# State-space scan beside a capacity-limited top-two mixture of experts

A Trainium2 kernel in raw Bass, and a series of changes to it. Each change is traced through the code, then its result is given.

The prologue normalises and transposes the tokens, routes each one to two experts, and runs 18 projections that feed gating (`z`) and a four-tap convolution (`xbc`). Then `STEPS` steps each pair one expert with one 128-token chunk of the scan. `fc1`, from fp16-split weights and gathered slot rows, and `fc2` run the expert, while `chunk_inputs`, `chunk_state`, `chunk_y` and `out_proj` run the chunk. PE writes eight PSUM banks that are reused across roles, ACT and DVE evacuate them, Pool stages chunks and scatters rows, and SP loads weights and slots. Each engine has its own hand-written queue, and counting semaphores alone order the queues; `pe.sem_inc(hid_ready, NB1)` and `pe.sem_inc(fc2_read, CH)` credit the banks that start out free.

## The inputs

The reference program's inputs, by name, type and shape:

~~~text
L0_attn_u: float32 [4, 256, 256]
L0_attn_W_in: float32 [1156, 256]
L0_attn_W_conv: float32 [640, 1, 4]
L0_attn_b_conv: float32 [640]
L0_attn_dt_bias: float32 [4]
L0_attn_A_log: float32 [4]
L0_attn_D: float32 [4]
L0_attn_norm_w: float32 [512]
L0_attn_W_out: float32 [256, 512]
L0_ffn_wg: float32 [256, 8]
L0_ffn_fc1_w: float32 [8, 256, 1024]
L0_ffn_fc1_b: float32 [8, 1024]
L0_ffn_fc2_w: float32 [8, 1024, 256]
L0_ffn_fc2_b: float32 [8, 256]
~~~

## The kernel

This version passes the check below. Parts that the changes do not touch are left out, as marked.

~~~python
from contextlib import ExitStack
import concourse.bass as bass
from concourse import mybir
F32 = mybir.dt.float32
BF16 = mybir.dt.bfloat16
I32 = mybir.dt.int32
U32 = mybir.dt.uint32
F16 = mybir.dt.float16
ALU = mybir.AluOpType
ACT = mybir.ActivationFunctionType
AX_X = mybir.AxisListType.X
P = 128
TAPS = 4
EPS = 1e-5
XN_SCALE = 1024.0
EXP1 = float(1 << 23)
DROPPED = float(1 << 20)
def layer(nc, x, w_in_t, w_small, head_params, channel_params, w_out_t,
          fc1_w, fc1_b, fc2_w, fc2_b, out):
    TOKENS, DM = x.shape
    KD = DM // P
    TILES = TOKENS // P
    HEADS = head_params.shape[1] // 3
    DI = w_out_t.shape[0]
    HT = DI // P
    STATE = (w_in_t.shape[1] - 2 * DI - HEADS) // 2
    EXPERTS, _, HIDDEN = fc1_w.shape
    FT = HIDDEN // P
    CHOICES = 2
    CAP = CHOICES * TOKENS // EXPERTS
    SLOTS = EXPERTS * CAP
    CH = CAP // P
    REC = DM + 2
    PARTS = 2
    SPAN = 512
    SPANS = TOKENS // SPAN
    TPS = SPAN // P
    SEQ = 256
    NSMALL = HEADS + EXPERTS
    CTILES = HT + 1
    assert HT == HEADS and STATE == 64 and CH == 2 and KD == 2
    slots_dram = nc.dram_tensor("expert_slots", [SLOTS, REC], F32).ap()
    moe_dram = nc.dram_tensor("moe_rows", [TOKENS, DM], F32).ap()
    with ExitStack() as ctx:
        def sb(name, shape, dt=F32):
            return ctx.enter_context(nc.sbuf_tensor(name, shape, dt))
        def sem(name):
            return ctx.enter_context(nc.semaphore(name))
        bank = [ctx.enter_context(nc.psum_tensor(f"bank{i}", [P, 512], F32)) for i in range(8)]
# ... lines 50 to 103 left out
        gsum = sb("gsum", [P, P])
        s_out = sb("s_out", [P, TILES, DM + 1])
        rms = sb("rms", [P, 4, TILES])
        w1 = sb("w1", [P, 2, KD, HIDDEN])
        w2 = sb("w2", [P, 2, FT, DM])
        b1 = sb("b1", [P, 2, FT])
        b2 = sb("b2", [P, 2, DM])
        slots = sb("slots", [P, 2, CH, REC])
        slots_t = sb("slots_t", [P, 2, PARTS, KD, CAP], F16)
        hid = sb("hid", [P, FT, CAP])
        w1s = sb("w1s", [P, 2, PARTS, KD, HIDDEN], F16)
        squares = sb("squares", [P, 2])
        scales = sb("scales", [P, 2, 3])
        eo = sb("eo", [P, 2, CH, DM])
        gate = sb("gate", [P, 2, CH])
        row_t = sb("row_t", [P, CH])
        row_i = sb("row_i", [P, 2, CH], I32)
        moe = w1[:, :, :, :].rearrange("p u k f -> p u (k f)").rearrange("p u (t c) -> p u t c", c=DM)
        xn = hid[:, :, :].rearrange("p f s -> p (f s)").rearrange("p (t c) -> p t c", c=DM)
        halves = [[rec[:, 0, t, 0:DM].bitcast(F16)[:, part * DM:(part + 1) * DM] for part in range(PARTS)]
                  for t in range(TILES)]
        x_loaded = [sem(f"x_loaded{i}") for i in range(2)]
# ... lines 126 to 215 left out
        moe_v = moe_dram.rearrange("(t p) d -> p t d", p=P)
        slots_v = slots_dram.rearrange("(e h p) r -> e p h r", p=P, h=CH)
        win_v = w_in_t.rearrange("(k p) c -> p k c", p=P)
        w1_v = fc1_w.rearrange("e (k p) f -> e p k f", p=P)
        w2_v = fc2_w.rearrange("e (f p) d -> e p f d", p=P)
        HALF = TILES // 2
        STEPS = EXPERTS
# ... lines 223 to 225 left out
        def d_skip(h):
            return heads[:, 2 * HEADS + h:2 * HEADS + h + 1]
        def tap(c, j):
            return chan[:, c * TAPS + j:c * TAPS + j + 1]
        def conv_bias(c):
            return chan[:, CTILES * TAPS + c:CTILES * TAPS + c + 1]
        def norm_w(h):
            return chan[:, CTILES * TAPS + CTILES + h:CTILES * TAPS + CTILES + h + 1]
        Z = [("z", m, n) for n in range(SPANS) for m in range(HT)]
        X = [("xbc", m, n) for n in range(SPANS) for m in [HT] + list(range(HT))]
        PROJ = Z[0:5] + X[0:8] + Z[5:7] + X[8:10]+Z[7:]
        PROJ_BANKS = [0, 1, 4, 5, 6, 7]
        NPB = len(PROJ_BANKS)
        WARM_UP = 14
        DECAY_AT = 6
        PLACES_AT = 5
        XBC = [(i, m, n) for i, (kind, m, n) in enumerate(PROJ) if kind == "xbc"]
        TRANSPOSED, FC1_BANKS, FC2_BANKS, SEG, CB_THEN_Y, OUT_THEN_STATE = 0, [1, 2], [3, 4], 5, 6, 7
        NB1 = len(FC1_BANKS)
        FIRST_SUM = bank[3][:, TILES * NSMALL:TILES * NSMALL + 1]
        PRODUCTS = [(0, 0), (0, 1), (1, 0)]
        def col0(kind, m):
            return m * P if kind == "z" else DI + m * P
        def convolved(c, n):
            return next(j for j, (_, m, nn) in enumerate(XBC) if (m, nn) == (c, n)) + 1
        block = ctx.enter_context(nc.Block())
        @block.sync
        def _(sp):
# ... lines 254 to 259 left out
            def load_w1(e, u):
                sp.dma_start(w1[:, u, :, :], w1_v[e:e + 1].rearrange("e p k f -> (e p) k f")
                             ).then_inc(w_loaded[0][u], 16)
            load_w1(0, 0)
            sp.wait_ge(zeros_ready, 1)
            for i in range(SLOTS // (4 * P)):
                dst = slots_dram[i * 4 * P:(i + 1) * 4 * P, :].rearrange("(p r) c -> p (r c)", p=P)
                sp.dma_start(dst, zeros[:, :]).then_inc(dram_cleared, 16)
            for i in range(TOKENS // (4 * P)):
                dst = moe_dram[i * 4 * P:(i + 1) * 4 * P, :].rearrange("(p r) c -> p (r c)", p=P)
                sp.dma_start(dst, zeros[:, 0:4 * DM]).then_inc(dram_cleared, 16)
            sp.dma_start(wout[:, :, :], w_out_t.rearrange("(h p) d -> p h d", p=P)).then_inc(wout_loaded, 16)
            def load_weights(e, u):
                sp.dma_start(w2[:, u, :, :], w2_v[e:e + 1].rearrange("e p f d -> (e p) f d")
                             ).then_inc(w_loaded[1][u], 16)
                sp.dma_start(b1[:, u, :], fc1_b[e:e + 1].rearrange("e p f -> (e p) f")
                             ).then_inc(bias_loaded[u], 16)
                sp.dma_start(b2[:, u, :], fc2_b[e:e + 1].to_broadcast([P, DM])
                             ).then_inc(bias_loaded[u], 16)
            def load_slots(e, u):
                sp.dma_start(slots[:, u, :, :], slots_v[e:e + 1].rearrange("e p h r -> (e p) h r")
                             ).then_inc(slots_loaded[u], 16)
            load_w1(1, 1)
            for _ in range(1):
                sp.wait_ge(low_ready, TILES)
                sp.dma_start(rec[:, 1, :, 0:DM], rec[:, 0, :, 0:DM]).then_inc(rec_copied, 16)
            load_weights(0, 0)
            load_weights(1, 1)
# ... lines 288 to 291 left out
            for e in range(STEPS - 2):
# ... lines 293 to 296 left out
                load_slots(e + 2, e % 2)
                sp.wait_ge(fc2_psum, (e + 1) * CH)
                sp.wait_ge(fc2_read, CH + (e + 1) * CH)
                load_weights(e + 2, e % 2)
            for u in range(2):
# ... lines 302 to 312 left out
        def _(pool):
            done = [0]
            def step(ins):
                done[0] += 1
                return ins.then_inc(pool_steps, 1)
            nc.gpsimd.memset(zeros[:, :], 0.0).then_inc(zeros_ready, 1)
            step(nc.gpsimd.memset(ident[:, :], 0.0))
            step(nc.gpsimd.memset(ident16[:, :], 0.0))
# ... lines 321 to 337 left out
            nc.gpsimd.affine_select(out=upto[:, :], in_=upto[:, :], compare_op=ALU.is_ge, fill=0.0,
                                    base=0, pattern=[[1, P]], channel_multiplier=-1).then_inc(masks_ready, 1)
            nc.gpsimd.memset(ones[:, :], 1.0).then_inc(masks_ready, 1)
            for k in range(CHOICES):
                nc.gpsimd.iota(rec[:, k, :, DM + 1], pattern=[[P, TILES]], base=1,
                               channel_multiplier=1, allow_small_or_imprecise_dtypes=True
                               ).then_inc(rec_numbered, 1)
            for t in range(TILES):
                pool.wait_ge(xn_ready[t % 2], t // 2 + 1)
                nc.gpsimd.tensor_scalar(halves[t][0], xn[:, t, :], XN_SCALE, None, ALU.mult).then_inc(high_ready, 1)
            pool.wait_ge(rec_numbered, CHOICES)
            pool.wait_ge(low_ready, TILES)
# ... lines 350 to 360 left out
            def stage(n):
                now = slice(n * P, (n + 1) * P)
                if n % TPS == 0:
                    pool.wait_ge(conv_read, (n // TPS + 1) * CTILES)
                if n >= 1:
                    pool.wait_ge(last_in_psum, n)
                nc.gpsimd.tensor_copy(x_chunk[:, :, :], xc[:, :, now]).then_inc(chunk_staged, 1)
                nc.gpsimd.tensor_copy(bc_chunk[:, :], bc[:, now]).then_inc(chunk_staged, 1)
                nc.gpsimd.tensor_tensor(
                    a_upto[:, :, :], a_dt[:, n, :].unsqueeze(2).to_broadcast([P, HEADS, P]),
                    upto[:, :].unsqueeze(1).to_broadcast([P, HEADS, P]), ALU.mult).then_inc(a_upto_ready, 1)
# ... lines 372 to 378 left out
            for e in range(STEPS):
# ... lines 380 to 382 left out
                for h in range(CH):
                    pool.wait_ge(eo_ready, e * CH + h + 1)
                    nc.gpsimd.indirect_dma_start(
                        out=moe_dram,
# ... lines 387 to 393 left out
        def _(act):
# ... lines 395 to 397 left out
            def act_transposed(t):
                act.wait_ge(xn_t_psum, t + 1)
                nc.scalar.copy(xn_t[:, :, t * P:(t + 1) * P],
                               bank[t % 2][:, 0:KD * P].rearrange("p (k c) -> p k c", k=KD)).then_inc(xn_t_ready, 1)
# ... lines 402 to 412 left out
            nc.scalar.activation(a_exp[:, :], a_log, ACT.Exp).then_inc(exp_out_ready, 1)
            act.wait_ge(exp_in_ready, 1)
            nc.scalar.activation(ex[:, :, :], lg[:, :, :], ACT.Exp).then_inc(exp_out_ready, 1)
            act.wait_ge(exp_in_ready, 2)
            nc.scalar.activation(dtw[:, 2, :, :], dtw[:, 1, :, :], ACT.Exp).then_inc(exp_out_ready, 1)
            def act_squares(e, pair, u, first=False):
                act.wait_ge(w_loaded[0][u], (pair + 1) * 16)
                if not first:
                    act.wait_ge(squares_psum, e)
                nc.scalar.activation(w1s[:, u, 0, :, :], w1[:, u, :, :], ACT.Square, accum_out=squares[:, 0:1]
                                     ).then_inc(squares_ready, 1)
            def act_high(e, u):
                act.wait_ge(scale_ready, e * 2 + 2)
                act.wait_ge(squares_ready, e + 1)
                nc.scalar.activation(w1s[:, u, 0, :, :], w1[:, u, :, :], ACT.Copy, scale=scales[:, u, 1:2]
                                     ).then_inc(w1_high, 1)
            def conv_silu(j):
                _, m, n = XBC[j]
                act.wait_ge(conv_ready, j + 1)
                dst = bc[:, n * SPAN:(n + 1) * SPAN] if m == HT else xc[:, m, n * SPAN:(n + 1) * SPAN]
                nc.scalar.activation(dst, conv[:, j % 4, :], ACT.Silu, bias=conv_bias(m)).then_inc(conv_read, 1)
                if m == HT:
                    act.wait_ge(conv_read, j + 1)
                    act.dma_start(c_low[:, n * SPAN:(n + 1) * SPAN], bc[STATE:2 * STATE, n * SPAN:(n + 1) * SPAN]
                                  ).then_inc(c_moved[n], 16)
            act_squares(0, 0, 0, first=True)
            j = 0
            for i, (kind, m, n) in enumerate(PROJ):
                if i == 2:
                    act_high(0, 0)
                if i == PLACES_AT + 4:
                    act.wait_ge(decay_psum, 1)
                    nc.scalar.activation(decay[:, :, :], bank[2][:, 0:TILES * HEADS].rearrange("p (t h) -> p t h", h=HEADS),
                                         ACT.Exp).then_inc(decay_ready, 1)
                src = bank[PROJ_BANKS[i % NPB]]
                if kind == "z":
                    act.wait_ge(proj_psum, i + 1)
                    nc.scalar.activation(zs[:, m, n * SPAN:(n + 1) * SPAN], src[:, :], ACT.Silu).then_inc(z_ready, 1)
                else:
# ... lines 452 to 454 left out
                    act.wait_ge(proj_psum, i + 1)
                    nc.scalar.activation(conv[:, j % 4, :], src[:, :], ACT.Copy, scale=tap(m, TAPS - 1)
                                         ).then_inc(tap_ready, 1)
                    j += 1
            for j in range(len(XBC) - 4, len(XBC)):
                conv_silu(j)
            def act_step(n, pair, u, first=False, last=False):
                act.wait_ge(bias_loaded[u], (pair + 1) * 32)
                for f in range(FT):
                    act.wait_ge(fc1_psum, n * FT + f + 1)
                    nc.scalar.activation(hid[:, f, :], bank[FC1_BANKS[f % NB1]][:, 0:CAP], ACT.Gelu,
                                         bias=b1[:, u, f:f + 1], scale=scales[:, u, 2:3]).then_inc(hid_ready, 1)
                    if f == 2 and not first:
                        act_square(n - 1)
                if not last:
                    act_squares(n + 1, pair + u, 1 - u)
                if not first:
                    act_store(n - 1)
                act.wait_ge(seg_psum, n + 1)
                nc.scalar.activation(mix[:, :, :], bank[SEG][:, :].rearrange("p (h l) -> p h l", h=HEADS),
                                     ACT.Exp).then_inc(seg_ready, 1)
                act.wait_ge(last_in_psum, n + 1)
                low = bank[OUT_THEN_STATE][0:STATE, :].rearrange("p (h l) -> p h l", h=HEADS)
                if u == 0:
                    nc.scalar.copy(b_tok[:, :], bank[OUT_THEN_STATE][:, 0:STATE]).then_inc(b_tok_ready, 1)
                    act_high(n + 1, 1 - u)
                    act.wait_ge(state_psum, pair + 1)
                    nc.scalar.copy(state[:, :, :], low).then_inc(state_ready, 1)
                else:
                    nc.scalar.activation(c_dec[:, :, :], low, ACT.Exp).then_inc(cexp_ready, 1)
                    if not last:
                        act_high(n + 1, 1 - u)
            def act_square(n):
                act.wait_ge(g_ready, n + 1)
                nc.scalar.square(gsq[:, :, :], g[:, :, :]).then_inc(gsq_ready, 1)
            def act_store(n):
                act.wait_ge(s_psum, n + 1)
                nc.scalar.copy(s_out[:, bass.ds(n, 1), :].rearrange("p a c -> p (a c)"),
                               bank[OUT_THEN_STATE][:, 0:DM + 1]).then_inc(s_ready, 1)
            act_step(0, 0, 0, first=True)
            with act.Fori(0, STEPS // 2 - 1) as i:
                act_step(i * 2 + 1, i, 1)
# ... lines 497 to 505 left out
        def _(dve):
            chained = [0]
            def link(ins):
                chained[0] += 1
                ins.then_inc(dve_steps, 1)
                dve.wait_ge(dve_steps, chained[0])
            def step(ins):
                chained[0] += 1
                ins.then_inc(dve_steps, 1)
            V = nc.vector
            def stats(i):
                dve.wait_ge(x_loaded[i], 16)
                for t in range(i * HALF, (i + 1) * HALF):
                    step(V.bn_stats(bn[:, t, :], x_sb[:, t, :]))
                dve.wait_ge(dve_steps, chained[0])
                for t in range(i * HALF, (i + 1) * HALF):
                    step(V.bn_aggr(mv[:, t, :], bn[:, t, :]))
                dve.wait_ge(dve_steps, chained[0])
                half = slice(i * HALF, (i + 1) * HALF)
                V.tensor_scalar(stat[:, 9, half], mv[:, half, 1], EPS, None, ALU.add).then_inc(var_ready, 1)
            def normalise(i):
                half = slice(i * HALF, (i + 1) * HALF)
                dve.wait_ge(std_ready, i + 1)
                link(V.reciprocal(rstd[:, half], std[:, half]))
                V.scalar_tensor_tensor(shift[:, half], mv[:, half, 0], -1.0, rstd[:, half], ALU.mult, ALU.mult
                                       ).then_inc(shift_ready, 1)
                for t in range(i * HALF, (i + 1) * HALF, 2):
                    V.tensor_scalar(xn[:, t, :], x_sb[:, t, :], mv[:, t, 0:1], rstd[:, t:t + 1],
                                    ALU.subtract, ALU.mult).then_inc(xn_ready[0], 1)
            def low_parts(tiles):
                for t in tiles:
                    dve.wait_ge(high_ready, t + 1)
                    V.scalar_tensor_tensor(halves[t][1], xn[:, t, :], XN_SCALE, halves[t][0], ALU.mult, ALU.subtract
                                           ).then_inc(low_ready, 1)
            def dve_scale(e, u, sums):
                dve.wait_ge(squares_psum, e + 1)
                V.tensor_scalar(scales[:, u, 0:1].bitcast(U32), sums.bitcast(U32), 24, None,
                                ALU.logical_shift_right).then_inc(exponent_ready, 1)
                dve.wait_ge(exponent_ready, e + 1)
                j = scales[:, u, 0:1].bitcast(I32)
                V.tensor_scalar(scales[:, u, 1:2].bitcast(I32), j, -EXP1, float(127 + 77) * EXP1, ALU.mult, ALU.add
                                ).then_inc(scale_ready, 1)
                V.tensor_scalar(scales[:, u, 2:3].bitcast(I32), j, EXP1, float(127 - 77 - 10) * EXP1, ALU.mult, ALU.add
                                ).then_inc(scale_ready, 1)
            def dve_low(e, u):
                dve.wait_ge(scale_ready, e * 2 + 2)
                dve.wait_ge(w1_high, e + 1)
                V.scalar_tensor_tensor(w1s[:, u, 1, :, :], w1[:, u, :, :], scales[:, u, 1:2], w1s[:, u, 0, :, :],
                                       ALU.mult, ALU.subtract).then_inc(w1_split, 1)
            stats(0)
# ... lines 556 to 559 left out
            def over_e(a):
                return a.unsqueeze(2).to_broadcast([P, a.shape[1], EXPERTS])
            small = bank[3][:, 0:TILES * NSMALL].rearrange("p (t c) -> p t c", c=NSMALL)
            logits = small[:, :, HEADS:NSMALL]
            scores = [sc[:, k, :, :] for k in range(CHOICES)]
            hots = [hot[:, k * TILES:(k + 1) * TILES, :] for k in range(CHOICES)]
# ... lines 566 to 572 left out
            def r(ins):
                r_count[0] += 1
                ins.then_inc(router_steps, 1)
            def d(ins):
                d_count[0] += 1
                ins.then_inc(dt_steps, 1)
            def after_r():
                dve.wait_ge(router_steps, r_count[0])
            def after_d():
                dve.wait_ge(dt_steps, d_count[0])
# ... lines 583 to 585 left out
            after_r()
            V.tensor_tensor(lg[:, :, :], logits, over_e(stat[:, 0, :]), ALU.subtract).then_inc(exp_in_ready, 1)
            after_d()
            V.scalar_tensor_tensor(dtw[:, 1, :, :], dtw[:, 0, :, :], -1.0, dtw[:, 0, :, :],
                                   ALU.mult, ALU.min).then_inc(exp_in_ready, 1)
            d(V.tensor_scalar(dtw[:, 7, :, :], dtw[:, 0, :, :], 0.0, None, ALU.max))
            dve.wait_ge(exp_out_ready, 2)
# ... lines 593 to 652 left out
            after_r()
            r(V.tensor_scalar(stat[:, 6, :], stat[:, 6, :], 1e-9, None, ALU.max))
            after_r()
            r(V.reciprocal(stat[:, 7, :], stat[:, 6, :]))
            after_r()
            for k in range(CHOICES):
                V.tensor_tensor(rec[:, k, :, DM], top[k], stat[:, 7, :], ALU.mult).then_inc(gates_ready, 1)
            low_parts(range(HALF, TILES))
            dve_scale(0, 0, FIRST_SUM)
            dve_low(0, 0)
            dve.wait_ge(place_psum, 1)
            places = bank[2][:, 0:P].rearrange("p (q e) -> p q e", e=EXPERTS)
            link(V.tensor_scalar(place[:, 0, :, :], places, float(CAP), DROPPED, ALU.is_ge, ALU.mult))
            link(V.tensor_tensor(place[:, 1, :, :], places, place[:, 0, :, :], ALU.add))
            link(V.tensor_tensor(place[:, 2, :, :], place[:, 1, :, :], slot0[:, :, :], ALU.add))
            link(V.tensor_tensor(place[:, 0, :, :], place[:, 2, :, :], hot[:, :, :], ALU.mult))
            link(V.tensor_reduce(slot_f[:, :], place[:, 0, :, :], AX_X, ALU.add))
            V.tensor_copy(slot_i[:, :], slot_f[:, :]).then_inc(slots_known, 1)
            def dve_slots(e, pair, u):
                dve.wait_ge(slots_t_psum, e + 1)
                V.tensor_copy(slots_t[:, u, :, :, :].rearrange("p a k s -> p (a k s)"), bank[TRANSPOSED][:, :].bitcast(F16)
                              ).then_inc(slots_t_ready, 1)
                dve.wait_ge(slots_loaded[u], (pair + 1) * 16)
                dve.wait_ge(eo_free, e + 1)
                V.tensor_copy(gate[:, u, :], slots[:, u, :, DM])
                V.tensor_scalar(row_t[:, :], slots[:, u, :, DM + 1], 0.0, DROPPED, ALU.is_equal, ALU.mult
                                ).then_inc(row_step, 1)
                dve.wait_ge(row_step, e + 1)
                V.scalar_tensor_tensor(row_i[:, u, :], slots[:, u, :, DM + 1], -1.0, row_t[:, :],
                                       ALU.add, ALU.add).then_inc(slot_info, 1)
            for j0 in range(0, len(XBC), 2):
                if j0 == DECAY_AT:
                    dve.wait_ge(decay_ready, 1)
                    V.tensor_tensor(decay[:, :, :], decay[:, :, :], dt_sb[:, :, :], ALU.mult).then_inc(decay_used, 1)
                for d in range(1, TAPS):
                    for j in (j0, j0 + 1):
                        i, m, n = XBC[j]
                        src = bank[PROJ_BANKS[i % NPB]][:, :].rearrange("p (b l) -> p b l", l=SEQ)
                        acc = conv[:, j % 4, :].rearrange("p (b l) -> p b l", l=SEQ)
                        if d == 1:
                            dve.wait_ge(tap_ready, j + 1)
                        else:
                            dve.wait_ge(conv_steps, 2 * (d - 2) + 2 * j0 + j - j0 + 1)
                        ins = V.scalar_tensor_tensor(acc[:, :, d:], src[:, :, 0:SEQ - d], tap(m, TAPS - 1 - d),
                                                     acc[:, :, d:], ALU.mult, ALU.add)
                        ins.then_inc(conv_steps if d < TAPS - 1 else conv_ready, 1)
            dve.sem_inc(eo_free, 2)
            dve_slots(0, 0, 0)
            dve.wait_ge(conv_read, len(XBC))
            dve.wait_ge(z_ready, HT * SPANS)
            def dve_step(n, pair, u, first=False, last=False):
                now = bass.ds(n * P, P)
                if not first:
                    sum_squares(n - 1)
                x_tok = bank[TRANSPOSED][:, :].rearrange("p (h l) -> p h l", h=HEADS)
                def per_step(a):
                    return a[:, bass.ds(n, 1), :].rearrange("p a h -> p (a h)").unsqueeze(2).to_broadcast([P, HEADS, P])
                dve.wait_ge(xt_psum, n + 1)
                V.tensor_tensor(xs[:, :, :], x_tok, per_step(dt_sb), ALU.mult).then_inc(xs_ready, 1)
                if u == 0:
                    V.tensor_tensor(xd[:, :, :], x_tok, per_step(decay), ALU.mult).then_inc(xd_ready, 1)
                dve.wait_ge(cb_psum, n + 1)
                V.tensor_tensor(cb[:, :], bank[CB_THEN_Y][:, 0:P], upto[:, :], ALU.mult).then_inc(cb_ready, 1)
                dve.wait_ge(cb_ready, n + 1)
                dve.wait_ge(seg_ready, n + 1)
                V.tensor_tensor(mix[:, :, :], mix[:, :, :], cb[:, :].unsqueeze(1).to_broadcast([P, HEADS, P]),
                                ALU.mult).then_inc(mix_ready, 1)
                if u == 1:
                    dve.wait_ge(cexp_ready, pair + 1)
                    V.tensor_tensor(c_dec[:, :, :], c_dec[:, :, :],
                                    c_low[:, now].unsqueeze(1).to_broadcast([STATE, HEADS, P]), ALU.mult
                                    ).then_inc(cdec_ready, 1)
                if not last:
                    dve_scale(n + 1, 1 - u, bank[CB_THEN_Y][:, P:P + 1])
                    dve_slots(n + 1, pair + u, 1 - u)
                    dve_low(n + 1, 1 - u)
                for h in range(CH):
                    if last and h == CH - 1:
                        dve_gated(n, now)
                    dve.wait_ge(fc2_psum, n * CH + h + 1)
                    V.tensor_tensor(eo[:, u, h, :], bank[FC2_BANKS[h]][:, 0:DM], b2[:, u, :], ALU.add
                                    ).then_inc(fc2_read, 1)
                    dve.wait_ge(fc2_read, CH + n * CH + h + 1)
                    V.tensor_scalar(eo[:, u, h, :], eo[:, u, h, :], gate[:, u, h:h + 1], None, ALU.mult
                                    ).then_inc(eo_ready, 1)
                if not last:
                    dve_gated(n, now)
            def dve_gated(n, now):
                dve.wait_ge(y_psum, n + 1)
                for h in range(HT):
                    V.scalar_tensor_tensor(g[:, h, :], xc[:, h, now], d_skip(h), bank[CB_THEN_Y][:, h * P:(h + 1) * P],
                                           ALU.mult, ALU.add).then_inc(y_read, 1)
                dve.wait_ge(y_read, n * HT + HT)
                V.tensor_tensor(g[:, :, :], g[:, :, :], zs[:, :, now], ALU.mult).then_inc(g_ready, 1)
            def sum_squares(n):
                dve.wait_ge(gsq_ready, n + 1)
                V.tensor_reduce(gsum[:, :], gsq[:, :, :].rearrange("p h l -> p l h"), AX_X, ALU.add
                                ).then_inc(gsum_ready, 1)
# ... lines 751 to 780 left out
        def _(pe):
            T = nc.tensor
# ... lines 783 to 787 left out
            def small_products(t):
                pe.wait_ge(xn_t_ready, t + 1)
                for k in range(KD):
                    last = T.matmul(bank[3][:, t * NSMALL:(t + 1) * NSMALL], xn_t[:, k, t * P:(t + 1) * P],
                                    wsmall[:, k, :], start=(k == 0), stop=(k == KD - 1))
                return last
# ... lines 794 to 804 left out
            def place_products():
                pe.wait_ge(hot_ready, 1)
                q = CHOICES * TILES
                rows = hot[:, :, :]
                T.matmul(bank[2][:, 0:q * EXPERTS], before16[:, :], rows.rearrange("p q e -> p (q e)"),
                         start=True, stop=False)
                for n in range(q - 1):
                    dst = bank[2][:, (n + 1) * EXPERTS:q * EXPERTS].rearrange("p (q e) -> p q e", e=EXPERTS)
                    last = T.matmul(dst, ones16[:, :],
                                    hot[:, n, :].unsqueeze(1).to_broadcast([P, q - 1 - n, EXPERTS]),
                                    start=False, stop=(n == q - 2))
                last.then_inc(place_psum, 1)
            def slots_transposed(e, pair, u):
                pe.wait_ge(slots_loaded[u], (pair + 1) * 16)
                for h in range(CH):
                    rows = slots[:, u, h, 0:DM].bitcast(F16)
                    for k in range(PARTS * KD):
                        last = T.transpose(bank[TRANSPOSED][:, :].bitcast(F16)[:, k * CAP + h * P:k * CAP + (h + 1) * P],
                                           rows[:, k * P:(k + 1) * P], ident16[:, :])
                last.then_inc(slots_t_psum, 1)
            def weight_squares(e, sums):
                pe.wait_ge(squares_ready, e + 1)
                T.matmul(sums, ones[:, :], squares[:, 0:1],
                         start=True, stop=True).then_inc(squares_psum, 1)
            def projected_read(i):
                kind, m, n = PROJ[i]
                if kind == "z":
                    pe.wait_ge(z_ready, Z.index((kind, m, n)) + 1)
                else:
                    pe.wait_ge(conv_ready, convolved(m, n))
            for i, (kind, m, n) in enumerate(PROJ):
                pe.wait_ge(win_loaded[0 if kind == "z" else 1], 16)
                if i == 2:
                    pe.wait_ge(exp_in_ready, 2)
                    weight_squares(0, FIRST_SUM)
                if i == PLACES_AT:
                    place_products()
                if i == PLACES_AT + 4:
                    pe.wait_ge(a_dt_ready, 1)
                    pe.wait_ge(slots_known, 1)
                    T.matmul(bank[2][:, 0:TILES * HEADS], later[:, :], a_dt[:, :, :].rearrange("p t h -> p (t h)"),
                             start=True, stop=True).then_inc(decay_psum, 1)
                if i == 0:
                    pe.wait_ge(xn_t_ready, TILES)
                if i >= NPB:
                    projected_read(i - NPB)
                c = col0(kind, m)
                for k in range(KD):
                    last = T.matmul(bank[PROJ_BANKS[i % NPB]][:, :], win[:, k, c:c + P], xn_t[:, k, n * SPAN:(n + 1) * SPAN],
                                    start=(k == 0), stop=(k == KD - 1))
                last.then_inc(proj_psum, 1)
            def fc1(n, pair, u, tiles=range(FT)):
                pe.wait_ge(slots_t_ready, n + 1)
                pe.wait_ge(w1_split, n + 1)
                for f in tiles:
                    pe.wait_ge(hid_ready, n * FT + f + 1)
                    for k in range(KD):
                        for a, b in PRODUCTS:
                            last = T.matmul(bank[FC1_BANKS[f % NB1]][:, 0:CAP], w1s[:, u, a, k, f * P:(f + 1) * P],
                                            slots_t[:, u, b, k, :], start=(k == 0 and (a, b) == PRODUCTS[0]),
                                            stop=(k == KD - 1 and (a, b) == PRODUCTS[-1]))
                    last.then_inc(fc1_psum, 1)
            def fc2(n, u, h):
                pe.wait_ge(fc2_read, n * CH + h + 1)
                for f in range(FT):
                    if h == 0:
                        pe.wait_ge(hid_ready, n * FT + NB1 + f + 1)
                    last = T.matmul(bank[FC2_BANKS[h]][:, 0:DM], hid[:, f, h * P:(h + 1) * P], w2[:, u, f, :],
                                    start=(f == 0), stop=(f == FT - 1))
                last.then_inc(fc2_psum, 1)
            def out_proj(n):
                dst = bank[OUT_THEN_STATE]
                pe.wait_ge(g_ready, n + 1)
                for h in range(HT):
                    T.matmul(dst[:, 0:DM], g[:, h, :], wout[:, h, :], start=(h == 0), stop=(h == HT - 1))
                pe.wait_ge(gsum_ready, n + 1)
                T.matmul(dst[:, DM:DM + 1], gsum[:, :], ones[:, 0:1], start=True, stop=True).then_inc(s_psum, 1)
            def chunk_inputs(n, pair, u, first):
                now = bass.ds(n * P, P)
                pe.wait_ge(chunk_staged, n * 2 + 2)
                pe.wait_ge(slots_t_ready, n + 1)
                for h in range(HT):
                    last = T.transpose(bank[TRANSPOSED][:, h * P:(h + 1) * P], x_chunk[:, h, :], ident[:, :])
                last.then_inc(xt_psum, 1)
                if not first:
                    pe.wait_ge(y_read, n * HT)
                T.matmul(bank[CB_THEN_Y][:, 0:P], bc_chunk[0:STATE, :], c_low[:, now],
                         start=True, stop=True).then_inc(cb_psum, 1)
                pe.wait_ge(a_upto_ready, n + 1)
                if not first:
                    pe.wait_ge(seg_ready, n)
                steps = a_upto[:, :, :].rearrange("p h l -> p (h l)")
                T.matmul(bank[SEG][:, :], later[:, :], steps, start=True, stop=True).then_inc(seg_psum, 1)
                if not first:
                    pe.wait_ge(s_ready, n)
                if u == 0:
                    T.transpose(bank[OUT_THEN_STATE][:, 0:P], bc_chunk[:, :], ident[:, :]).then_inc(last_in_psum, 1)
                else:
                    T.matmul(bank[OUT_THEN_STATE][0:STATE, :], ones[:, 0:STATE], steps,
                             start=True, stop=True).then_inc(last_in_psum, 1)
            def chunk_state(pair):
                pe.wait_ge(xd_ready, pair + 1)
                pe.wait_ge(b_tok_ready, pair + 1)
                T.matmul(bank[OUT_THEN_STATE][0:STATE, :], b_tok[:, :], xd[:, :, :].rearrange("p h l -> p (h l)"),
                         start=True, stop=True).then_inc(state_psum, 1)
            def chunk_y(n, pair, u, last):
                pe.wait_ge(xs_ready, n + 1)
                pe.wait_ge(mix_ready, n + 1)
                if not last:
                    pe.wait_ge(scale_ready, (n + 2) * 2)
                if u == 1:
                    pe.wait_ge(state_ready, pair + 1)
                    pe.wait_ge(cdec_ready, pair + 1)
                for h in range(HEADS):
                    dst = bank[CB_THEN_Y][:, h * P:(h + 1) * P]
                    last = T.matmul(dst, xs[:, h, :], mix[:, h, :], start=True, stop=(u == 0))
                    if u == 1:
                        last = T.matmul(dst, state[:, h, :], c_dec[:, h, :], start=False, stop=True)
                last.then_inc(y_psum, 1)
            def pe_step(n, pair, u, first=False, last=False):
                fc1(n, pair, u, range(NB1) if first else range(FT))
                if first:
                    pe.wait_ge(conv_ready, len(XBC))
                    pe.wait_ge(z_ready, HT * SPANS)
                    for m in range(SPANS):
                        pe.wait_ge(c_moved[m], 16)
                    pe.wait_ge(wout_scaled, HT)
                else:
                    out_proj(n - 1)
                chunk_inputs(n, pair, u, first)
                if first:
                    fc1(n, pair, u, range(NB1, FT))
                pe.wait_ge(xs_ready, n + 1)
                if u == 0:
                    pe.wait_ge(xd_ready, pair + 1)
                if not last:
                    pe.wait_ge(cb_ready, n + 1)
                    weight_squares(n + 1, bank[CB_THEN_Y][:, P:P + 1])
                    slots_transposed(n + 1, pair + u, 1 - u)
                pe.wait_ge(w_loaded[1][u], (pair + 1) * 16)
                fc2(n, u, 0)
                if u == 0:
                    chunk_state(pair)
                if last:
                    chunk_y(n, pair, u, last)
                fc2(n, u, 1)
                if u == 1:
                    pe.wait_ge(cexp_ready, pair + 1)
                if not last:
                    chunk_y(n, pair, u, last)
            for i in range(2):
                projected_read(len(PROJ) - NPB + i)
            pe.wait_ge(decay_ready, 1)
            slots_transposed(0, 0, 0)
            pe.sem_inc(hid_ready, NB1)
            pe.sem_inc(fc2_read, CH)
            pe_step(0, 0, 0, first=True)
            with pe.Fori(0, STEPS // 2 - 1) as i:
                pe_step(i * 2 + 1, i, 1)
                pe_step(i * 2 + 2, i + 1, 0)
            pe_step(STEPS - 1, STEPS // 2 - 1, 1, last=True)
            out_proj(STEPS - 1)
def kernel(**inputs):
# ... lines 968 to 993 left out
    args = [nc.dram_tensor(k, v.shape, mybir.dt.from_np(v.dtype), kind="ExternalInput").ap() for k, v in arrays.items()]
    args.append(nc.dram_tensor("out", arrays["x"].shape, F32, kind="ExternalOutput").ap())
# ... lines 996 to 999 left out
~~~

## The check

Each version is built for the chip and then run in the instruction-level simulator with its race detector on. The run must end, and the outputs must be finite and agree with the reference within bounds. A version can fail by a data race (a PSUM bank conflict among them), a semaphore race, a deadlock, NaN or inf, wrong values, a read of memory that it has not written, or a refusal by the build. The simulator fills memory that was never written with NaN and refuses most reads of bytes that still belong to an earlier tile.

## Change 1, to the kernel above

~~~diff
--- before.py
+++ after.py
@@ -685,6 +685,9 @@
                     dve.wait_ge(decay_ready, 1)
                     V.tensor_tensor(decay[:, :, :], decay[:, :, :], dt_sb[:, :, :], ALU.mult).then_inc(decay_used, 1)
                 for d in range(1, TAPS):
+                    if j0 == len(XBC) - 2 and d == TAPS - 1:
+                        dve.sem_inc(eo_free, 2)
+                        dve_slots(0, 0, 0)
                     for j in (j0, j0 + 1):
                         i, m, n = XBC[j]
                         src = bank[PROJ_BANKS[i % NPB]][:, :].rearrange("p (b l) -> p b l", l=SEQ)
@@ -696,8 +699,6 @@
                         ins = V.scalar_tensor_tensor(acc[:, :, d:], src[:, :, 0:SEQ - d], tap(m, TAPS - 1 - d),
                                                      acc[:, :, d:], ALU.mult, ALU.add)
                         ins.then_inc(conv_steps if d < TAPS - 1 else conv_ready, 1)
-            dve.sem_inc(eo_free, 2)
-            dve_slots(0, 0, 0)
             dve.wait_ge(conv_read, len(XBC))
             dve.wait_ge(z_ready, HT * SPANS)
             def dve_step(n, pair, u, first=False, last=False):
@@ -844,7 +845,7 @@
                     pe.wait_ge(slots_known, 1)
                     T.matmul(bank[2][:, 0:TILES * HEADS], later[:, :], a_dt[:, :, :].rearrange("p t h -> p (t h)"),
                              start=True, stop=True).then_inc(decay_psum, 1)
-                if i == 0:
+                if i == 1:
                     pe.wait_ge(xn_t_ready, TILES)
                 if i >= NPB:
                     projected_read(i - NPB)
@@ -858,6 +859,8 @@
                 pe.wait_ge(w1_split, n + 1)
                 for f in tiles:
                     pe.wait_ge(hid_ready, n * FT + f + 1)
+                    if FC1_BANKS[f % NB1] in FC2_BANKS:
+                        pe.wait_ge(fc2_read, n * CH + 1 + FC2_BANKS.index(FC1_BANKS[f % NB1]))
                     for k in range(KD):
                         for a, b in PRODUCTS:
                             last = T.matmul(bank[FC1_BANKS[f % NB1]][:, 0:CAP], w1s[:, u, a, k, f * P:(f + 1) * P],
@@ -865,10 +868,9 @@
                                             stop=(k == KD - 1 and (a, b) == PRODUCTS[-1]))
                     last.then_inc(fc1_psum, 1)
             def fc2(n, u, h):
+                pe.wait_ge(hid_ready, (n + 1) * FT + NB1)
                 pe.wait_ge(fc2_read, n * CH + h + 1)
                 for f in range(FT):
-                    if h == 0:
-                        pe.wait_ge(hid_ready, n * FT + NB1 + f + 1)
                     last = T.matmul(bank[FC2_BANKS[h]][:, 0:DM], hid[:, f, h * P:(h + 1) * P], w2[:, u, f, :],
                                     start=(f == 0), stop=(f == FT - 1))
                 last.then_inc(fc2_psum, 1)
@@ -938,9 +940,9 @@
                 if u == 0:
                     pe.wait_ge(xd_ready, pair + 1)
                 if not last:
+                    slots_transposed(n + 1, pair + u, 1 - u)
                     pe.wait_ge(cb_ready, n + 1)
                     weight_squares(n + 1, bank[CB_THEN_Y][:, P:P + 1])
-                    slots_transposed(n + 1, pair + u, 1 - u)
                 pe.wait_ge(w_loaded[1][u], (pair + 1) * 16)
                 fc2(n, u, 0)
                 if u == 0:
@@ -952,10 +954,13 @@
                     pe.wait_ge(cexp_ready, pair + 1)
                 if not last:
                     chunk_y(n, pair, u, last)
-            for i in range(2):
-                projected_read(len(PROJ) - NPB + i)
+            projected_read(len(PROJ) - NPB + PROJ_BANKS.index(TRANSPOSED))
+            slots_transposed(0, 0, 0)
+            for b in FC1_BANKS:
+                if b in PROJ_BANKS:
+                    projected_read(len(PROJ) - NPB + PROJ_BANKS.index(b))
             pe.wait_ge(decay_ready, 1)
-            slots_transposed(0, 0, 0)
+            pe.wait_ge(scale_ready, 2)
             pe.sem_inc(hid_ready, NB1)
             pe.sem_inc(fc2_read, CH)
             pe_step(0, 0, 0, first=True)
~~~

The change moves `dve_slots(0, 0, 0)` into the last convolution pass, issues the first projection ahead of the full `xn_t_ready` wait, makes `fc2` wait for all of `hid`, and reorders `slots_transposed`. Two things are to be checked: whether every read of the transposes in `bank[0]` precedes the first projection's write there, and whether `slots_t_psum` can arrive without the `conv_ready` increments held back behind it.

`act_transposed(t)` reads `bank[t % 2]` and raises `xn_t_ready`; projection 0 writes `bank[0]`, and `TILES` (8) is now awaited at `i == 1`. `small_products(t)` opens with `pe.wait_ge(xn_t_ready, t + 1)` and fills block t of `bank[3]`. DVE raises `exp_in_ready` after reading `logits` over all 8 blocks, and PE waits for that at `i == 2`. The projection loop, printed whole, makes no such call, so the call for tile 7, with its wait for 8, stands ahead of projection 0. Every `bank[0]` read is over by then.

DVE enters `dve_slots(0, 0, 0)` with `conv_ready` at 8; only j = 8 and 9 lack their last tap. On PE the loop's largest demand is 7, and `slots_transposed(0, 0, 0)` follows `projected_read(12)`, which asks for 8. The slot rows derive from `rec` and `slot_i`, and DVE's writes to both stand before the convolution loop. `eo_free` receives 2 just ahead. So `slots_t_psum` arrives and increments 9 and 10 follow.

Inside a step, `slots_transposed` still follows `xs_ready` and `xd_ready`, and the new `hid_ready` wait in `fc2` needs only Gelus whose `fc1` products are already queued.

Verdict: it passes the check.

Result: the version passed the check.

## Change 2, to the kernel above

This one passes the check and is taken as given; a later change starts from it.

~~~diff
--- before.py
+++ after.py
@@ -858,6 +858,8 @@
                 pe.wait_ge(w1_split, n + 1)
                 for f in tiles:
                     pe.wait_ge(hid_ready, n * FT + f + 1)
+                    if FC1_BANKS[f % NB1] in FC2_BANKS:
+                        pe.wait_ge(fc2_read, n * CH + 1 + FC2_BANKS.index(FC1_BANKS[f % NB1]))
                     for k in range(KD):
                         for a, b in PRODUCTS:
                             last = T.matmul(bank[FC1_BANKS[f % NB1]][:, 0:CAP], w1s[:, u, a, k, f * P:(f + 1) * P],
@@ -865,10 +867,9 @@
                                             stop=(k == KD - 1 and (a, b) == PRODUCTS[-1]))
                     last.then_inc(fc1_psum, 1)
             def fc2(n, u, h):
+                pe.wait_ge(hid_ready, (n + 1) * FT + NB1)
                 pe.wait_ge(fc2_read, n * CH + h + 1)
                 for f in range(FT):
-                    if h == 0:
-                        pe.wait_ge(hid_ready, n * FT + NB1 + f + 1)
                     last = T.matmul(bank[FC2_BANKS[h]][:, 0:DM], hid[:, f, h * P:(h + 1) * P], w2[:, u, f, :],
                                     start=(f == 0), stop=(f == FT - 1))
                 last.then_inc(fc2_psum, 1)
~~~

## Change 3, on top of change 2

~~~diff
--- before.py
+++ after.py
@@ -113,6 +113,7 @@
         hid = sb("hid", [P, FT, CAP])
         w1s = sb("w1s", [P, 2, PARTS, KD, HIDDEN], F16)
         squares = sb("squares", [P, 2])
+        nothing = sb("nothing", [P, 1])
         scales = sb("scales", [P, 2, 3])
         eo = sb("eo", [P, 2, CH, DM])
         gate = sb("gate", [P, 2, CH])
@@ -234,13 +235,14 @@
         Z = [("z", m, n) for n in range(SPANS) for m in range(HT)]
         X = [("xbc", m, n) for n in range(SPANS) for m in [HT] + list(range(HT))]
         PROJ = Z[0:5] + X[0:8] + Z[5:7] + X[8:10]+Z[7:]
-        PROJ_BANKS = [0, 1, 4, 5, 6, 7]
+        PROJ_BANKS = [5, 0, 1, 6, 7, 4]
         NPB = len(PROJ_BANKS)
         WARM_UP = 14
+        SQUARES_AT = 8
         DECAY_AT = 6
         PLACES_AT = 5
         XBC = [(i, m, n) for i, (kind, m, n) in enumerate(PROJ) if kind == "xbc"]
-        TRANSPOSED, FC1_BANKS, FC2_BANKS, SEG, CB_THEN_Y, OUT_THEN_STATE = 0, [1, 2], [3, 4], 5, 6, 7
+        TRANSPOSED, FC1_BANKS, FC2_BANKS, SEG, CB_THEN_Y, OUT_THEN_STATE = 0, [1, 2, 3, 4], [3, 4], 5, 6, 7
         NB1 = len(FC1_BANKS)
         FIRST_SUM = bank[3][:, TILES * NSMALL:TILES * NSMALL + 1]
         PRODUCTS = [(0, 0), (0, 1), (1, 0)]
@@ -440,6 +442,8 @@
             for i, (kind, m, n) in enumerate(PROJ):
                 if i == 2:
                     act_high(0, 0)
+                if i == SQUARES_AT:
+                    act_squares(1, 0, 1)
                 if i == PLACES_AT + 4:
                     act.wait_ge(decay_psum, 1)
                     nc.scalar.activation(decay[:, :, :], bank[2][:, 0:TILES * HEADS].rearrange("p (t h) -> p t h", h=HEADS),
@@ -458,6 +462,9 @@
                     j += 1
             for j in range(len(XBC) - 4, len(XBC)):
                 conv_silu(j)
+            def gelu_table():
+                nc.scalar.activation(nothing[:, :], zeros[:, 0:1], ACT.Gelu)
+            gelu_table()
             def act_step(n, pair, u, first=False, last=False):
                 act.wait_ge(bias_loaded[u], (pair + 1) * 32)
                 for f in range(FT):
@@ -466,7 +473,7 @@
                                          bias=b1[:, u, f:f + 1], scale=scales[:, u, 2:3]).then_inc(hid_ready, 1)
                     if f == 2 and not first:
                         act_square(n - 1)
-                if not last:
+                if not first and not last:
                     act_squares(n + 1, pair + u, 1 - u)
                 if not first:
                     act_store(n - 1)
@@ -478,12 +485,14 @@
                 if u == 0:
                     nc.scalar.copy(b_tok[:, :], bank[OUT_THEN_STATE][:, 0:STATE]).then_inc(b_tok_ready, 1)
                     act_high(n + 1, 1 - u)
+                    gelu_table()
                     act.wait_ge(state_psum, pair + 1)
                     nc.scalar.copy(state[:, :, :], low).then_inc(state_ready, 1)
                 else:
                     nc.scalar.activation(c_dec[:, :, :], low, ACT.Exp).then_inc(cexp_ready, 1)
                     if not last:
                         act_high(n + 1, 1 - u)
+                        gelu_table()
             def act_square(n):
                 act.wait_ge(g_ready, n + 1)
                 nc.scalar.square(gsq[:, :, :], g[:, :, :]).then_inc(gsq_ready, 1)
@@ -685,6 +694,9 @@
                     dve.wait_ge(decay_ready, 1)
                     V.tensor_tensor(decay[:, :, :], decay[:, :, :], dt_sb[:, :, :], ALU.mult).then_inc(decay_used, 1)
                 for d in range(1, TAPS):
+                    if j0 == len(XBC) - 2 and d == TAPS - 1:
+                        dve.sem_inc(eo_free, 2)
+                        dve_slots(0, 0, 0)
                     for j in (j0, j0 + 1):
                         i, m, n = XBC[j]
                         src = bank[PROJ_BANKS[i % NPB]][:, :].rearrange("p (b l) -> p b l", l=SEQ)
@@ -696,8 +708,6 @@
                         ins = V.scalar_tensor_tensor(acc[:, :, d:], src[:, :, 0:SEQ - d], tap(m, TAPS - 1 - d),
                                                      acc[:, :, d:], ALU.mult, ALU.add)
                         ins.then_inc(conv_steps if d < TAPS - 1 else conv_ready, 1)
-            dve.sem_inc(eo_free, 2)
-            dve_slots(0, 0, 0)
             dve.wait_ge(conv_read, len(XBC))
             dve.wait_ge(z_ready, HT * SPANS)
             def dve_step(n, pair, u, first=False, last=False):
@@ -844,7 +854,7 @@
                     pe.wait_ge(slots_known, 1)
                     T.matmul(bank[2][:, 0:TILES * HEADS], later[:, :], a_dt[:, :, :].rearrange("p t h -> p (t h)"),
                              start=True, stop=True).then_inc(decay_psum, 1)
-                if i == 0:
+                if i == 1:
                     pe.wait_ge(xn_t_ready, TILES)
                 if i >= NPB:
                     projected_read(i - NPB)
~~~

The change gives `fc1` four banks, reorders `PROJ_BANKS`, adds `gelu_table`, moves the second expert's `act_squares` into the projections and `dve_slots(0, 0, 0)` into the last convolution pass, and delays one `xn_t_ready` wait. Two things are to be checked: whether `dve_slots` can finish there without the `conv_ready` increments behind it, and whether the last projections in banks 1 and 4 are read before `fc1` writes them.

DVE reaches the moved `dve_slots(0, 0, 0)` with `conv_ready` at 8, since j = 0 to 7 are complete. PE's queue ahead of `slots_transposed(0, 0, 0)` asks for `projected_read(12)`, now bank 5 and `conv_ready` 8, then `projected_read(13)`, bank 0 and `z_ready` 6, then `decay_ready`. ACT raises the last two inside its projection loop, ahead of the closing `conv_silu` calls that need 9 and 10. `slots_t_psum` does not depend on the increments held back, and `dve_slots` finishes.

Projection 14 is the last in bank 1. `slots_t_ready` comes from DVE after its `tap_ready` 10 wait, hence after ACT's read of projection 16; the Trainium skill's PSUM page calls ACT's queue strictly first-in first-out, so 14 has been read as well.

Projection 17, `Z[7]`, is in bank 4, and ACT's Silu on it follows 16. The first `fc1` covers four blocks, and f = 3 writes bank 4. Its waits are `hid_ready` 4, met by the credit of 4, and `fc2_read` 2, met by the credit of 2. `z_ready` 8 is awaited only after that call. PE's write and ACT's read of bank 4 are unordered.

Verdict: it fails with a data race.

Result: the version failed with a data race.

~~~text
PsumBankConflict: PSUM bank conflict (core 0): PE WRITE(bank4) and the earlier Activation READ(bank4) both use PSUM bank 4, partitions 0-31, and nothing orders them: the earlier instruction is Activation instruction #50 and engine PE is only synchronized with Activation instructions through #49. Two engines may not access one 2048-byte PSUM bank within the same 32-partition quadrant at the same time, reads included and whether or not their bytes overlap (here partitions 0-127 on Activation and 0-127 on PE): the bank is one single-ported RAM per partition and the hardware does not arbitrate. On trn2 the NEFF runs to completion and NRT reports TRAINIUM_NC_ERROR_TYPE_PSUM_COLLISION (NRT_EXEC_COMPLETED_WITH_ERR, code 1004), a colliding read can return corrupted data and a colliding Activation or DVE write is mostly dropped; measured for every pairing of a PE write, an Activation read or write and a DVE read or write in one block, clean across quadrants and across banks. Order the two with a semaphore wait, or put them on different banks. (neuron-cc's scheduler fences such pairs, in a pass concourse does not run; Tile serializes the accesses to each PSUM bank.)
[cut]
~~~

## Change 4, on top of change 1

~~~diff
--- before.py
+++ after.py
@@ -113,6 +113,7 @@
         hid = sb("hid", [P, FT, CAP])
         w1s = sb("w1s", [P, 2, PARTS, KD, HIDDEN], F16)
         squares = sb("squares", [P, 2])
+        nothing = sb("nothing", [P, 1])
         scales = sb("scales", [P, 2, 3])
         eo = sb("eo", [P, 2, CH, DM])
         gate = sb("gate", [P, 2, CH])
@@ -234,13 +235,14 @@
         Z = [("z", m, n) for n in range(SPANS) for m in range(HT)]
         X = [("xbc", m, n) for n in range(SPANS) for m in [HT] + list(range(HT))]
         PROJ = Z[0:5] + X[0:8] + Z[5:7] + X[8:10]+Z[7:]
-        PROJ_BANKS = [0, 1, 4, 5, 6, 7]
+        PROJ_BANKS = [5, 0, 1, 6, 7, 4]
         NPB = len(PROJ_BANKS)
         WARM_UP = 14
+        SQUARES_AT = 8
         DECAY_AT = 6
         PLACES_AT = 5
         XBC = [(i, m, n) for i, (kind, m, n) in enumerate(PROJ) if kind == "xbc"]
-        TRANSPOSED, FC1_BANKS, FC2_BANKS, SEG, CB_THEN_Y, OUT_THEN_STATE = 0, [1, 2], [3, 4], 5, 6, 7
+        TRANSPOSED, FC1_BANKS, FC2_BANKS, SEG, CB_THEN_Y, OUT_THEN_STATE = 0, [1, 2, 3, 4], [3, 4], 5, 6, 7
         NB1 = len(FC1_BANKS)
         FIRST_SUM = bank[3][:, TILES * NSMALL:TILES * NSMALL + 1]
         PRODUCTS = [(0, 0), (0, 1), (1, 0)]
@@ -440,6 +442,8 @@
             for i, (kind, m, n) in enumerate(PROJ):
                 if i == 2:
                     act_high(0, 0)
+                if i == SQUARES_AT:
+                    act_squares(1, 0, 1)
                 if i == PLACES_AT + 4:
                     act.wait_ge(decay_psum, 1)
                     nc.scalar.activation(decay[:, :, :], bank[2][:, 0:TILES * HEADS].rearrange("p (t h) -> p t h", h=HEADS),
@@ -458,6 +462,9 @@
                     j += 1
             for j in range(len(XBC) - 4, len(XBC)):
                 conv_silu(j)
+            def gelu_table():
+                nc.scalar.activation(nothing[:, :], zeros[:, 0:1], ACT.Gelu)
+            gelu_table()
             def act_step(n, pair, u, first=False, last=False):
                 act.wait_ge(bias_loaded[u], (pair + 1) * 32)
                 for f in range(FT):
@@ -466,7 +473,7 @@
                                          bias=b1[:, u, f:f + 1], scale=scales[:, u, 2:3]).then_inc(hid_ready, 1)
                     if f == 2 and not first:
                         act_square(n - 1)
-                if not last:
+                if not first and not last:
                     act_squares(n + 1, pair + u, 1 - u)
                 if not first:
                     act_store(n - 1)
@@ -478,12 +485,14 @@
                 if u == 0:
                     nc.scalar.copy(b_tok[:, :], bank[OUT_THEN_STATE][:, 0:STATE]).then_inc(b_tok_ready, 1)
                     act_high(n + 1, 1 - u)
+                    gelu_table()
                     act.wait_ge(state_psum, pair + 1)
                     nc.scalar.copy(state[:, :, :], low).then_inc(state_ready, 1)
                 else:
                     nc.scalar.activation(c_dec[:, :, :], low, ACT.Exp).then_inc(cexp_ready, 1)
                     if not last:
                         act_high(n + 1, 1 - u)
+                        gelu_table()
             def act_square(n):
                 act.wait_ge(g_ready, n + 1)
                 nc.scalar.square(gsq[:, :, :], g[:, :, :]).then_inc(gsq_ready, 1)
@@ -685,9 +694,6 @@
                     dve.wait_ge(decay_ready, 1)
                     V.tensor_tensor(decay[:, :, :], decay[:, :, :], dt_sb[:, :, :], ALU.mult).then_inc(decay_used, 1)
                 for d in range(1, TAPS):
-                    if j0 == len(XBC) - 2 and d == TAPS - 1:
-                        dve.sem_inc(eo_free, 2)
-                        dve_slots(0, 0, 0)
                     for j in (j0, j0 + 1):
                         i, m, n = XBC[j]
                         src = bank[PROJ_BANKS[i % NPB]][:, :].rearrange("p (b l) -> p b l", l=SEQ)
@@ -699,6 +705,8 @@
                         ins = V.scalar_tensor_tensor(acc[:, :, d:], src[:, :, 0:SEQ - d], tap(m, TAPS - 1 - d),
                                                      acc[:, :, d:], ALU.mult, ALU.add)
                         ins.then_inc(conv_steps if d < TAPS - 1 else conv_ready, 1)
+            dve.sem_inc(eo_free, 2)
+            dve_slots(0, 0, 0)
             dve.wait_ge(conv_read, len(XBC))
             dve.wait_ge(z_ready, HT * SPANS)
             def dve_step(n, pair, u, first=False, last=False):
~~~

The change gives `fc1` four banks, reorders `PROJ_BANKS`, adds `gelu_table`, runs the second expert's `act_squares` during the projections, and returns `dve_slots(0, 0, 0)` to after the convolution loop. Two things are to be checked: whether `fc1`'s waits cover every earlier read of banks 1 to 4, and whether the early `act_squares` overwrites `squares` only after the first expert's sum is taken.

Projections 13, 14 and 17 are now the last in banks 0, 1 and 4. PE's prologue awaits `z_ready` 6 for bank 0, then 7 and 8 as it walks `FC1_BANKS`. Bank 2's readers are covered by `slots_known` at `i == 9` and by `decay_ready`, bank 3's by `exp_in_ready` 2 and `scale_ready` 2.

In the steps `hid_ready` carries a credit of 4, so block f waits for the Gelu of block f - 4, the last Gelu to read its bank. In banks 3 and 4 `fc1` also waits for `fc2_read` 2n + 1 and 2n + 2; less the credit of 2, these are DVE's two reads of step n - 1. `fc2` waits for `(n + 1) * FT + NB1`, every Gelu of step n. All reads of banks 1 to 4 are covered.

`act_squares(1, 0, 1)` at `i == 8` writes `squares[:, 0:1]` after `squares_psum` 1, which PE raises on the `weight_squares(0)` matmul that read it. `if not first and not last` removes step 0's call, so `weight_squares(1)` reads this sum, and the next writer, `act_squares` for expert 2, waits for `squares_psum` 2.

Verdict: it passes the check.

Result: the version passed the check.

## Change 5, to the kernel above

~~~diff
--- before.py
+++ after.py
@@ -938,9 +938,9 @@
                 if u == 0:
                     pe.wait_ge(xd_ready, pair + 1)
                 if not last:
+                    slots_transposed(n + 1, pair + u, 1 - u)
                     pe.wait_ge(cb_ready, n + 1)
                     weight_squares(n + 1, bank[CB_THEN_Y][:, P:P + 1])
-                    slots_transposed(n + 1, pair + u, 1 - u)
                 pe.wait_ge(w_loaded[1][u], (pair + 1) * 16)
                 fc2(n, u, 0)
                 if u == 0:
@@ -952,10 +952,13 @@
                     pe.wait_ge(cexp_ready, pair + 1)
                 if not last:
                     chunk_y(n, pair, u, last)
-            for i in range(2):
-                projected_read(len(PROJ) - NPB + i)
+            projected_read(len(PROJ) - NPB + PROJ_BANKS.index(TRANSPOSED))
+            slots_transposed(0, 0, 0)
+            for b in FC1_BANKS:
+                if b in PROJ_BANKS:
+                    projected_read(len(PROJ) - NPB + PROJ_BANKS.index(b))
             pe.wait_ge(decay_ready, 1)
-            slots_transposed(0, 0, 0)
+            pe.wait_ge(scale_ready, 2)
             pe.sem_inc(hid_ready, NB1)
             pe.sem_inc(fc2_read, CH)
             pe_step(0, 0, 0, first=True)
~~~

The change issues `slots_transposed` before the `cb_ready` wait and `weight_squares` in each step, and in the prologue right after bank 0's last projection is read, with a `scale_ready` wait added. Two things are to be checked: whether every reader of `bank[TRANSPOSED]` has finished before each `slots_transposed` writes it, and whether `slots_loaded` can arrive without the `weight_squares` now queued behind it.

`bank[0]` has three kinds of reader inside the steps: DVE's `slots_t` copy, the `xs` product and, for u = 0, the `xd` product. `chunk_inputs` waits for `slots_t_ready` n + 1 before its transposes, and `xs_ready` n + 1 and `xd_ready` `pair + 1` still stand ahead of the moved `slots_transposed`. In the prologue the bank's last projection is number 12, and `projected_read(12)` waits for `conv_ready` 8, its final tap. Bank 1's `z_ready` 6 and `decay_ready` for bank 2 still precede `fc1`. Every reader is finished.

`slots_transposed(n + 1, ...)` waits on `slots_loaded[1 - u]`. From step 1 on, that buffer was last read for expert n - 1, by `slots_transposed` and `dve_slots`. The `fc1` of step n has already passed `slots_t_ready` n + 1 and `w1_split` n + 1, which DVE raises after both. SP's trip before that load ends on `fc2_psum` and `fc2_read` of step n - 2. None of this needs `weight_squares(n + 1)`, so the load arrives.

`weight_squares` keeps `cb_ready` directly ahead of it, and `chunk_y` still waits for `scale_ready`. The added `scale_ready` 2 is raised by `dve_scale(0, 0, FIRST_SUM)`, before DVE's convolution loop.

Verdict: it passes the check.

Result: the version passed the check.
